# A change to a kernel

A Trainium2 kernel in raw Bass. Each change is traced through the code before it is run; then its result is given, and at the end why.

## The inputs

From the reference program:

~~~python
kernel_name = 'mk_flamingo_gated_d2_seqx_r8_9feb47'
~~~

The reference program's inputs, by name, type and shape:

~~~text
x: float32 [128, 64, 128]
ctx_768: float32 [128, 64, 96]
g_xattn: float32 [2]
g_ffn: float32 [2]
L0_xattn_wq: float32 [128, 128]
L0_xattn_bq: float32 [128]
L0_xattn_wk: float32 [96, 128]
L0_xattn_bk: float32 [128]
L0_xattn_wv: float32 [96, 128]
L0_xattn_bv: float32 [128]
L0_xattn_wo: float32 [128, 128]
L0_xattn_bo: float32 [128]
L0_ffn_proj_w: float32 [6, 128]
L0_ffn_anchors: float32 [6, 6]
L0_ffn_routing_temp: float32 []
L0_ffn_w1: float32 [6, 128, 64]
L0_ffn_w2: float32 [6, 64, 128]
L1_xattn_Wq: float32 [128, 128]
L1_xattn_bq: float32 [128]
L1_xattn_Wk: float32 [96, 128]
L1_xattn_bk: float32 [128]
L1_xattn_Wv: float32 [96, 128]
L1_xattn_bv: float32 [128]
L1_ffn_Wg: float32 [128, 8]
L1_ffn_W1: float32 [8, 128, 256]
L1_ffn_W2: float32 [8, 128, 256]
L1_ffn_W3: float32 [8, 256, 128]
~~~

## The kernel

This version passes the check below. Parts that the changes do not touch are left out, as marked.

~~~python
from contextlib import ExitStack
import concourse.bass as bass
from concourse import mybir
ALU = mybir.AluOpType
ACT = mybir.ActivationFunctionType
F32 = mybir.dt.float32
BF16 = mybir.dt.bfloat16
I32 = mybir.dt.int32
U32 = mybir.dt.uint32
AX_X = mybir.AxisListType.X
P = 128
B, S, D = 128, 64, 128
DC = 96
TILES = B * S // P
GT = 4
G = TILES // GT
GB = GT * P // S
# ... lines 18 to 24 stand in the diff
E1, HID1 = 8, 256
TP = 2 * P
ROW = D + 2
REGION = B * S + TP
MAX_TILES = B * S // TP
DTILES = 2 * B * S // TP + E1 - 1
DUMMY_TILES = E1 - 1
EPS = 1e-5
SCALE0 = float(DH) ** -0.5
SCALE1 = float(D) ** -0.5
QUANT_TEMP = 0.3
FAR = 1e30
def static(t):
    return isinstance(t, int)
# ... lines 39 to 47 left out
def wait_alone(eng, semaphore, value):
    eng.wait_ge(semaphore, value)
    eng.nop(nofuse=True)
def inverse_deviation(pool, stats, minus_half, rstd, rstd_step, g):
    pool.tensor_scalar(rstd, stats[:, :, 1], EPS, None, ALU.add).then_inc(rstd_step, 1)
    wait_alone(pool, rstd_step, 2 * g + 1)
    pool.tensor_tensor(rstd, rstd, minus_half, ALU.pow).then_inc(rstd_step, 1)
class Shared:
    pass
def load_constants(nc, sb, psum, sem, c, a, X, dispatch):
# ... lines 58 to 64 left out
    c.tile_number = sb("tile_number", [1, DTILES], F32)
    c.ctxT = [sb(f"ctxT{i}", [DC, GW], F32) for i in range(2)]
    c.loaded = [sem(f"loaded{i}") for i in range(2)]
    c.minus_half = sb("minus_half", [P, GT], F32)
# ... lines 69 to 76 stand in the diff
    c.gates_in = sb("gates_in", [P, 4], F32)
    c.gates = sb("gates", [P, 4], F32)
    c.wq0 = sb("wq0", [D, D], F32)
    c.wk0 = sb("wk0", [DC, D], F32)
# ... lines 81 to 105 left out
    c.bv1_rows = sb("bv1_rows", [P, D], F32)
    c.out_bias1 = sb("out_bias1", [P, D], F32)
    c.w_route1 = sb("w_route1", [D, E1], F32)
    c.w12 = sb("w12", [D, E1, 2, HID1], F32)
# ... lines 110 to 118 stand in the diff
    loads = sem("loads")
    tanh_done = sem("tanh_done")
    gated = sem("gated")
    bias_mm = sem("bias_mm")
# ... lines 123 to 125 left out
    def spread(ap, n):
        return ap.rearrange("(a n) -> a n", a=1).broadcast_to([P, n])
    now = [
        (c.ident[:], a["const_ident"]),
        (c.gates_in[:, 0:2], spread(a["g_xattn"], 2)), (c.gates_in[:, 2:4], spread(a["g_ffn"], 2)),
        (c.wk0[:], a["L0_xattn_wk"]), (c.wq0[:], a["L0_xattn_wq"]), (c.wv0[:], a["L0_xattn_wv"]),
        (c.head_of_group[:], a["const_head_of_group"]), (c.head_cols_f[:], a["const_head_cols"]),
        *[(dst[half:half + D // 2, :], a[name].rearrange("(h r) -> r h", h=2))
# ... lines 134 to 140 stand in the diff
        (c.expert_cols_f[:], a["const_expert_cols"].rearrange("p (c n) -> p c n", c=C0)),
        (c.expert_number[:], spread(a["const_expert_number"], E1)),
        (c.anchors[:].rearrange("p e d -> p (e d)"), spread(a["L0_ffn_anchors"].rearrange("e d -> (e d)"), E0 * E0)),
        (c.temp_in[:], spread(a["L0_ffn_routing_temp"], 1)),
# ... lines 145 to 159 left out
    with nc.Block() as block:
        @block.sync
        def _(sp):
            for g in range(2):
                load_group(sp, c, a, X, g, g)
# ... lines 165 to 168 left out
        def _(pool):
            pool.memset(c.parts[:], 0.0)
# ... lines 171 to 175 left out
        @block.vector
        def _(dve):
            for v in c.v_heads:
                dve.memset(v[:], 0.0)
# ... lines 180 to 186 stand in the diff
            dve.tensor_scalar(c.bo0_gated[:], c.bo0_rows[:], c.gates[:, 0:1], None, ALU.mult).then_inc(gated, 1)
            dve.wait_ge(bias_mm, 2)
            dve.tensor_copy(c.w_route0[:], bank[:, 256:256 + E0])
            dve.wait_ge(gated, 2)
            dve.tensor_tensor(c.out_bias0[:], bank[:, 0:D], c.bo0_gated[:], ALU.add)
        @block.tensor
        def _(pe):
            pe.wait_ge(loads, 16 * len(now))
            pe.transpose(bank[:, 256:256 + E0], c.w_route0_in[:], c.ident[0:E0, 0:E0]).then_inc(bias_mm, 1)
# ... lines 196 to 198 left out
def load_group(sp, c, a, X, g, par):
    sp.dma_start(X[:, bass.ts(g, GT), :],
                 a["x"].rearrange("(t b) s d -> (b s) t d", b=2)[:, bass.ts(g, GT), :]).then_inc(c.loaded[par], 16)
    sp.dma_start(c.ctxT[par][:], a["ctx_T"][:, bass.ts(g, GW)]).then_inc(c.loaded[par], 16)
# ... lines 203 to 208 left out
def later_constants(dve, c, dispatch):
    dve.wait_ge(c.later_loads, 16 * len(c.later))
    dve.tensor_copy(c.earlier[:], c.earlier_f[:])
    dve.tensor_copy(c.expert_cols[:], c.expert_cols_f[:])
    dve.tensor_scalar(c.temp[:], c.temp_in[:], 0.1, None, ALU.max).then_inc(c.temp_step, 1)
    dve.tensor_scalar(c.w3[:].rearrange("p e b d -> p (e b d)"), c.w3_in[:].rearrange("p e b d -> p (e b d)"),
                      c.gates[:, 3:4], None, ALU.mult)
    dve.wait_ge(c.temp_step, 1)
    dve.reciprocal(c.half_over_temp[:, 0:1], c.temp[:]).then_inc(c.temp_step, 1)
    dve.tensor_scalar(c.w2_0[:].rearrange("p c d -> p (c d)"), c.w2_0_in[:].rearrange("p c d -> p (c d)"),
                      c.gates[:, 2:3], None, ALU.mult)
    dve.tensor_scalar(c.wv1[:], c.wv1_in[:], c.gates[0:DC, 1:2], None, ALU.mult)
    dve.tensor_scalar(c.out_bias1[:], c.bv1_rows[:], c.gates[:, 1:2], None, ALU.mult)
    dve.wait_ge(c.temp_step, 2)
    dve.tensor_scalar(c.half_over_temp[:, 1:2], c.half_over_temp[:, 0:1], 0.5, None, ALU.mult)
    dve.wait_ge(c.filled, 1)
    dve.tensor_copy(dispatch.fill[:, :, :, D], c.fill_tokens[:])
def attention_of_layer0(nc, sb, psum, sem, c, a, X, dispatch):
# ... lines 227 to 232 stand in the diff
    qT = [sb(f"a_qT{i}", [P, 2, GT, S], F32) for i in range(2)]
    kT = sb("a_kT", [P, 2, GT, S], F32)
# ... lines 235 to 246 stand in the diff
    probsT_bank = psum("a_probsT_bank", [P, 512], F32)
# ... lines 248 to 268 stand in the diff
    def values_of_pairs(par, half, u, at):
        to = c.v_heads[par][half].rearrange("p b (m u) w -> p u (b m) w", u=2)[:, u, :, 2 * DH * u + at:2 * DH * u + at + DH]
        return to, prep[half].rearrange("p (n u w) -> p u n w", u=2, w=DH)[:, u]
    def tile_now(t, lag):
        return None if static(t) and not 0 <= t - lag < TILES else t - lag
    def group_at(g0, more):
        return None if static(g0) and g0 + more >= G else g0 + more
    with nc.Block() as block:
        @block.sync
        def _(sp):
            def load(g, par):
                sp.wait_ge(prep_mm, PREP * (g - 2) + 4)
                load_group(sp, c, a, X, g, par)
# ... lines 282 to 287 left out
        def _(dve):
            def layer_stats(g, par):
                dve.wait_ge(loaded[par], 32 * ((g - par) // 2) + 32)
                if not static(g) or g >= 1:
                    dve.wait_ge(xn_ready, g)
                for j in range(GT):
                    last = dve.bn_stats(stats6[:, j, :], X[:, g * GT + j, :])
                last.then_inc(bn_done, 1)
                wait_alone(dve, bn_done, g + 1)
# ... lines 297 to 310 stand in the diff
                    dve.wait_ge(pv_mm, GT * (g - 1))
                for u in range(2):
                    last = dve.tensor_copy(*values_of_pairs(par, slice(S, P), u, DH))
                last.then_inc(v_odd_ev, 1)
            def step(t, u, g0):
                if static(t) and t == TILES:
                    later_constants(dve, c, dispatch)
                n, m = tile_now(t, 0), tile_now(t, 2)
                if m is not None:
                    dve.wait_ge(exp_done, m + 1)
                    dve.reduce_sum(denom[:], probs[u % 2][:].rearrange("p (h k) -> p h k", k=S), AX_X).then_inc(sum_done, 1)
                if n is not None:
                    dve.wait_ge(scores_mm, n + 1)
                    dve.tensor_reduce(neg_max[:], scores[u % 2][:].rearrange("p a (h k) -> p (a h) k", k=S), AX_X,
# ... lines 325 to 359 stand in the diff
                    dve.wait_ge(raw_ready, n + 1)
                    if not static(n) or n >= 1:
                        dve.wait_ge(y_mm, n)
                    dve.tensor_tensor(heads_outT[:], heads_raw[:], pv[:, 1], ALU.mult).then_inc(o_ready, 1)
                if u % GT == 0:
# ... lines 365 to 393 stand in the diff
                                   c.out_bias0[:].unsqueeze(1).broadcast_to([P, GT, D]), ALU.add).then_inc(bias_added, 1)
            def spread_k(g, par):
                wait_alone(pool, prep_ev, PREP * g + 2)
                if not static(g) or g >= 2:
                    wait_alone(pool, scores_mm, GT * (g - 1))
                for j in range(4):
                    last = pool.tensor_scalar(keys_of_head(par, j), kT[:],
                                              c.head_of_group[:, j:j + 1], None, ALU.mult)
                last.then_inc(k_heads_ready, 1)
            def step(t, u, g0):
                if u % GT == 0:
                    g = group_at(g0, 2)
                    if g is not None:
                        deviation(g)
                if u % GT == 1:
                    g = group_at(g0, 1)
                    if g is not None:
                        spread_k(g, (u // GT + 1) % 2)
                    g = group_at(g0, 2)
# ... lines 413 to 415 left out
            add_bias(0)
            deviation(1)
            add_bias(1)
            loop_steps(pool, 2 * GT, TILES // (2 * GT) - 2, LAST, step)
# ... lines 420 to 425 stand in the diff
                    act.copy(xnT[:], prep[:]).then_inc(prep_ev, 1)
                elif k == 1:
                    if not static(g) or g >= 1:
                        act.wait_ge(k_heads_ready, g)
                    for h in range(2):
                        last = act.activation(kT[:, h], prep[:, bass.ts(h, GW // 2)], ACT.Identity,
                                              bias=c.bk0[:, h:h + 1])
                    last.then_inc(prep_ev, 1)
                elif k == 2:
                    if not static(g) or g >= 2:
                        act.wait_ge(scores_mm, GT * (g - 1))
                    for h in range(2):
                        last = act.activation(qT[par][:, h], prep[:, bass.ts(h, GW // 2)], ACT.Identity,
                                              bias=c.bq0[:, h:h + 1])
                    last.then_inc(prep_ev, 1)
                else:
                    if not static(g) or g >= 2:
                        act.wait_ge(pv_mm, GT * (g - 1))
                    for u in range(2):
                        last = act.copy(*values_of_pairs(par, slice(0, S), u, 0))
                    last.then_inc(prep_ev, 1)
            def step(t, u, g0):
                n = tile_now(t, 1)
                if n is not None:
                    act.wait_ge(sub_mm, n + 1)
                    if not static(n) or n >= 2:
                        act.wait_ge(pT_mm, 2 * n - 2)
                    act.activation(probs[(u + 1) % 2][:], scores[(u + 1) % 2][:].rearrange("p a n -> p (a n)"), ACT.Exp,
                                   scale=SCALE0).then_inc(exp_done, 1)
                def keep_transposed(n, half):
                    act.wait_ge(pT_mm, 2 * n + 1 + half)
                    if half == 0 and (not static(n) or n >= 2):
                        act.wait_ge(pv_mm, n - 1)
                    act.copy(probsT[u % 2][:, half * HU // 2:(half + 1) * HU // 2, :].rearrange("p u q -> p (u q)"),
                             probsT_bank[:]).then_inc(pT_ev, 1)
                g = group_at(g0, 1)
                if u % GT == 0 and g is not None:
                    evacuate(g, (u // GT + 1) % 2, 0)
                if tile_now(t, 2) is not None:
                    keep_transposed(t - 2, 0)
                n = tile_now(t, 3)
                if n is not None:
# ... lines 468 to 470 left out
                    act.copy(heads_raw[:], pv[:, 0]).then_inc(raw_ready, 1)
                g = group_at(g0, 1)
                if g is not None:
                    for k in PREP_AT[u % GT]:
# ... lines 475 to 490 stand in the diff
            def prepare(g, par, k):
                if k == 0:
                    if not static(g) or g >= 1:
                        pe.wait_ge(prep_ev, PREP * g)
                        pe.wait_ge(v_odd_ev, g)
                    pe.wait_ge(xn_ready, g + 1)
                    for j in range(GT):
                        last = pe.transpose(prep[:, bass.ts(j, P)], xn[:, j, :], c.ident[:])
                else:
                    pe.wait_ge(prep_ev, PREP * g + k)
                if k == 1:
                    pe.wait_ge(loaded[par], 32 * ((g - par) // 2) + 32)
                if k in (1, 2):
                    w, src = ((c.wk0, ctxT[par]), (c.wq0, xnT))[k - 1]
                    for h in range(2):
                        for odd in range(2):
                            last = pe.matmul(prep[S * odd:S * odd + S, bass.ts(h, GW // 2)], w[:, bass.ts(h, D // 2)],
                                             src[:].rearrange("p (t b q) -> p b t q", b=2, q=S)[:, odd],
                                             start=True, stop=True)
                if k == 3:
                    for b in range(GB):
                        for odd in range(2):
                            last = pe.matmul(prep[S * odd:S * odd + S, bass.ts(b, D // 2)], ctxT[par][:, bass.ts(b, S)],
                                             c.wv0[:].rearrange("p (u h w) -> p h u w", h=2, w=DH)[:, odd],
                                             start=True, stop=True)
                last.then_inc(prep_mm, 1)
            def step(t, u, g0):
                n = tile_now(t, 0)
                if n is not None:
# ... lines 520 to 522 left out
                    if tile == 0:
                        pe.wait_ge(prep_ev, PREP * g0 + 3)
                        pe.wait_ge(k_heads_ready, g0 + 1)
                    for h in range(2):
                        for s in range(2):
                            for b in range(2):
                                rows_in = slice(S * b + 32 * s, S * b + 32 * s + 32)
                                last = pe.matmul(scores[u % 2][S * b:S * b + S, s, bass.ts(h, 4 * S)],
                                                 qT[par][rows_in, h, tile, :],
                                                 k_heads[par][rows_in, tile, h].rearrange("p j k -> p (j k)"),
                                                 start=(h == 0), stop=True, skip_group_check=True)
                    last.then_inc(scores_mm, 1)
# ... lines 535 to 542 stand in the diff
                if u % GT == 0 and g is not None:
                    prepare(g, (u // GT + 1) % 2, 0)
# ... lines 545 to 551 stand in the diff
                def transpose_probs(half):
                    for k in range(HU // 2):
                        last = pe.transpose(probsT_bank[:, bass.ts(k, P)],
                                            probs[u % 2][:, bass.ts(half * HU // 2 + k, P)], c.ident[:])
                    last.then_inc(pT_mm, 1)
                n = tile_now(t, 2)
                if n is not None:
                    pe.wait_ge(exp_done, n + 1)
                    if not static(n) or n >= 1:
                        pe.wait_ge(pT_ev, 2 * n)
# ... lines 562 to 585 stand in the diff
                    for k in PREP_AT[u % GT]:
                        prepare(g, (u // GT + 1) % 2, k)
                n = tile_now(t, 2)
# ... lines 589 to 595 stand in the diff
                    if tile_now(t, 4) is not None:
                        pe.wait_ge(x_updated, t - 3)
                    pe.transpose(rows_ps, parts[:], c.ident_bf[:]).then_inc(rows_mm, 1)
            for k in range(PREP):
                prepare(0, 0, k)
            loop_steps(pe, 2 * GT, TILES // (2 * GT) - 2, LAST, step)
# ... lines 602 to 612 left out
class LayerNorm:
    def __init__(self, name, sb, sem, c, X, own_rows=True, eps_on_vector=False):
        self.c, self.X = c, X
# ... lines 616 to 620 left out
        self.stats = sb(f"{name}_stats", [P, GT, 2], F32)
        self.rstd = sb(f"{name}_rstd", [P, GT], F32)
        self.minus_mean = sb(f"{name}_minus_mean", [P, GT], F32)
        self.offset_ready = sem(f"{name}_offset_ready")
        if own_rows:
            self.xn = sb(f"{name}_xn", [P, GT, D], F32)
        self.bn_done, self.stats_done = sem(f"{name}_bn_done"), sem(f"{name}_stats_done")
        self.rstd_step, self.xn_ready = sem(f"{name}_rstd_step"), sem(f"{name}_xn_ready")
# ... lines 629 to 632 left out
    def tile_statistics(self, dve, g, j):
        dve.bn_stats(self.stats6[:, j, :], self.X[:, g * GT + j, :]).then_inc(self.bn_done, 1)
    def aggregate(self, dve, g):
        if not static(g) or g >= 1:
            dve.wait_ge(self.xn_ready, g)
        wait_alone(dve, self.bn_done, GT * (g + 1))
        for j in range(GT):
            last = dve.bn_aggr(self.stats[:, j, :], self.stats6[:, j, :])
        last.then_inc(self.aggregated if self.eps_on_vector else self.stats_done, 1)
    def add_eps(self, dve, g):
        dve.wait_ge(self.aggregated, g + 1)
        dve.tensor_scalar(self.variance[:], self.stats[:, :, 1], EPS, None, ALU.add).then_inc(self.stats_done, 1)
    def deviation(self, pool, g):
        wait_alone(pool, self.stats_done, g + 1)
        if self.eps_on_vector:
            pool.tensor_tensor(self.rstd[:], self.variance[:], self.c.minus_half[:], ALU.pow).then_inc(self.rstd_step, 2)
            return
        inverse_deviation(pool, self.stats[:], self.c.minus_half[:], self.rstd[:], self.rstd_step, g)
    def rows(self, dve, g, transposed):
        dve.wait_ge(self.rstd_step, 2 * g + 2)
# ... lines 653 to 657 left out
        last.then_inc(self.xn_ready, 1)
    def offset(self, dve, g):
        dve.wait_ge(self.rstd_step, 2 * g + 2)
        if not static(g) or g >= 1:
            dve.wait_ge(self.xn_ready, g)
        dve.scalar_tensor_tensor(out=self.minus_mean[:], in0=self.stats[:, :, 0], scalar=-1.0, in1=self.rstd[:],
                                 op0=ALU.mult, op1=ALU.mult).then_inc(self.offset_ready, 1)
    def rows_on_scalar(self, act, g, out):
        act.wait_ge(self.offset_ready, g + 1)
        for j in range(GT):
            last = act.activation(out[:, j, 0:D], self.X[:, g * GT + j, :], ACT.Identity,
                                  bias=self.minus_mean[:, j:j + 1], scale=self.rstd[:, j:j + 1])
        last.then_inc(self.xn_ready, 1)
class TopTwo:
    def __init__(self, name, sb, sem, c, experts, weighed, logits=None):
# ... lines 673 to 692 left out
    def choose(self, dve, g, meanwhile=None):
# ... lines 694 to 702 left out
        dve.tensor_tensor(self.gap[:], self.sorted[:, :, 0], self.sorted[:, :, 1], ALU.subtract).then_inc(self.gap_ready, 1)
# ... lines 704 to 712 left out
    def gap_tanh(self, act, g):
        act.wait_ge(self.gap_ready, g + (2 if self.e < 8 else 1))
        act.activation(self.tanh[:], self.gap[:], ACT.Tanh, scale=0.5).then_inc(self.tanh_ready, 1)
    def shares(self, dve, g, p1, p2):
        dve.wait_ge(self.tanh_ready, g + 1)
        dve.tensor_scalar(p1, self.tanh[:], 0.5, 0.5, ALU.mult, ALU.add).then_inc(self.op_done, 1)
        dve.tensor_scalar(p2, self.tanh[:], -0.5, 0.5, ALU.mult, ALU.add).then_inc(self.op_done, 1)
    def weigh(self, dve, g):
        dve.wait_ge(self.op_done, self.ops * g + 6)
        dve.tensor_tensor(self.first, self.first, self.wide(self.p1), ALU.mult).then_inc(self.op_done, 1)
        dve.tensor_tensor(self.second, self.second, self.wide(self.p2), ALU.mult).then_inc(self.op_done, 1)
        dve.wait_ge(self.op_done, self.ops * g + 8)
        dve.tensor_tensor(self.weights[:], self.first, self.second, ALU.add).then_inc(self.op_done, 1)
def mixture_of_layer0(nc, sb, psum, sem, c, X):
    ln = LayerNorm("b", sb, sem, c, X)
# ... lines 728 to 744 left out
    spread_mm, y_mm, x_updated = sem("b_spread_mm"), sem("b_y_mm"), sem("b_x_updated")
    weighted_ready = sem("b_weighted")
    LAG = 3
    with nc.Block() as block:
# ... lines 749 to 757 left out
        def _(dve):
            def route(n):
                dve.wait_ge(q_ready, n + 1)
                dve.tensor_tensor(q_anchor[:], q[:].unsqueeze(2).broadcast_to([P, GT, E0, E0]),
                                  c.anchors[:].unsqueeze(1).broadcast_to([P, GT, E0, E0]), ALU.mult).then_inc(dot_step, 1)
# ... lines 763 to 765 left out
                dve.tensor_scalar(top.logits[:, :, 0:E0], dot[:], float(E0), c.half_over_temp[:, 1:2], ALU.subtract,
                                  ALU.mult).then_inc(dot_step, 1)
# ... lines 768 to 785 left out
            def weigh_hidden(n, par, k):
                dve.wait_ge(spread_mm, C0 * n + k + 1)
# ... lines 788 to 790 left out
                dve.tensor_tensor(weighted[par][:, k, :], hidden[par][:, k, :], spread[(C0 * par + k) % 2][:],
                                  ALU.mult).then_inc(weighted_ready, 1)
            def step(g, par):
# ... lines 794 to 822 left out
                if n is not None:
                    dve.wait_ge(y_mm, n + 1)
                    dve.tensor_tensor(X[:, bass.ts(n, GT), :], y[:].rearrange("p (t d) -> p t d", t=GT),
                                      X[:, bass.ts(n, GT), :], ALU.add).then_inc(x_updated, 1)
# ... lines 827 to 830 left out
        def _(act):
            def normalise(n):
                if not static(n) or n >= 1:
                    act.wait_ge(xn_transposed, n)
                ln.rows_on_scalar(act, n, ln.xn)
# ... lines 836 to 840 left out
            def step(g, par):
                m, n = group_now(g, 1), group_now(g, 2)
                if m is not None:
# ... lines 844 to 846 left out
                    act.activation(q[:].rearrange("p t e -> p (t e)"), z[:, 0:GT * E0], ACT.Tanh,
                                   scale=1.0 / QUANT_TEMP).then_inc(q_ready, 1)
                    gelu(m, 1 - par, 0)
                if n is not None:
                    act.wait_ge(w_mm, n + 1)
                    if not static(n) or n >= 1:
                        act.wait_ge(spread_mm, C0 * n)
                    act.copy(w_rows[:], w_rows_ps).then_inc(w_ready, 1)
# ... lines 855 to 858 left out
                if w is not None:
# ... lines 860 to 863 left out
                    act.copy(xnT[par][:], tr[:]).then_inc(xT_ready, 1)
# ... lines 865 to 868 left out
        def _(pe):
            def spread_weights(n, par, k):
                if k == 2 or not static(n) or n >= 1:
                    pe.wait_ge(weighted_ready, C0 * n + k - 1)
                pe.matmul(spread[(C0 * par + k) % 2][:], c.expert_cols[:, k, :], w_rows[:],
                          start=True, stop=True).then_inc(spread_mm, 1)
# ... lines 875 to 879 left out
            def step(g, par):
# ... lines 881 to 914 left out
                if w is not None:
                    pe.wait_ge(ln.xn_ready, w + 1)
# ... lines 917 to 926 left out
class Dispatch:
    def __init__(self, nc, sb, sem):
        self.rows = nc.dram_tensor("sorted_rows", (E1 * REGION + DUMMY_TILES * TP, ROW), F32).ap()
# ... lines 930 to 936 left out
        self.tiles = sb("plan_tiles", [1, E1], F32)
# ... lines 938 to 978 left out
def attention_and_routing_of_layer1(nc, sb, psum, sem, c, a, X, dispatch, out):
    ln = LayerNorm("c", sb, sem, c, X, eps_on_vector=True)
# ... lines 981 to 985 left out
    neg_max = sb("c_neg_max", [P, GT], F32)
    shifted = sb("c_shifted", [P, GT, S], F32)
    probs = c.probs1
    probsT = sb("c_probsT", [P, GT, P], F32)
    values = c.values1
    rec = sb("c_rec", [P, GT], F32)
# ... lines 992 to 1001 left out
    rec_done, x_updated = sem("c_rec_done"), sem("c_x_updated")
    ln2 = LayerNorm("r", sb, sem, c, X, own_rows=False, eps_on_vector=True)
# ... lines 1004 to 1019 left out
    with nc.Block() as block:
        @block.sync
        def _(sp):
            def load(g, par):
                if not static(g) or g >= 2:
                    sp.wait_ge(ctx_transposed, g - 1)
                sp.dma_start(ctx_in[par][:],
                             a["ctx_768"].rearrange("(t b) s d -> (b s) t d", b=2)[:, bass.ts(g, GT), :]).then_inc(loaded[par], 16)
# ... lines 1028 to 1063 left out
        def _(dve):
            def places(r, par):
                dve.wait_ge(ranks_mm, r + 1)
                dve.wait_ge(next_row_done, r + 1)
                dve.tensor_tensor(place[:], ranks[:, 0:GT * E1].rearrange("p (t e) -> p t e", e=E1),
                                  dispatch.next_row[:].unsqueeze(1).broadcast_to([P, GT, E1]), ALU.add).then_inc(place_step, 1)
# ... lines 1070 to 1072 left out
                dve.tensor_tensor(picked[:], top.picks[:], place[:].unsqueeze(1).broadcast_to([P, 2, GT, E1]),
                                  ALU.mult).then_inc(place_step, 1)
# ... lines 1075 to 1078 left out
            def step(g, par):
# ... lines 1080 to 1085 left out
                if n is not None:
                    dve.wait_ge(out_mm, n + 1)
                    dve.reciprocal(rec[:].rearrange("p (a b) -> p a b", a=2),
                                   out_bank[:, :, D:2 * (D + 1):D + 1]).then_inc(rec_done, 1)
                    next_tile()
                    dve.wait_ge(rec_done, n + 1)
# ... lines 1092 to 1096 left out
                if n is not None:
# ... lines 1098 to 1104 left out
                    dve.tensor_tensor(shifted[:], s_bank[:, 0:GT * S].rearrange("p (t k) -> p t k", k=S),
                                      neg_max[:].unsqueeze(2).broadcast_to([P, GT, S]), ALU.add).then_inc(shifted_ready, 1)
# ... lines 1107 to 1147 left out
                if n is not None:
# ... lines 1149 to 1151 left out
                    dve.tensor_tensor(values[1 - par][:, :, 0:D], v_bank[:].rearrange("p (t d) -> p t d", t=GT),
                                      c.out_bias1[:].unsqueeze(1).broadcast_to([P, GT, D]), ALU.add).then_inc(v_ready, 1)
# ... lines 1154 to 1162 left out
        def _(act):
            def step(g, par):
                r = group_now(g, 4)
                if r is not None:
                    act.wait_ge(ln2.xn_ready, r + 1)
                    act.copy(send[par][1][:, :, 0:D], send[par][0][:, :, 0:D]).then_inc(second_row_ready, 1)
# ... lines 1169 to 1171 left out
                    act.copy(xrT[:], tr[:]).then_inc(xrT_ready, 1)
                n = group_now(g, 2)
                if n is not None:
# ... lines 1175 to 1177 left out
                    for b in range(2):
                        half = slice(S * b, S * b + S)
# ... lines 1180 to 1182 left out
                if m is not None:
# ... lines 1184 to 1186 left out
                    act.activation(qT[:], q_bank[:], ACT.Identity, bias=c.bq1[:, 0:1]).then_inc(q_ready, 1)
                w = group_now(g, 0)
                if w is not None:
# ... lines 1190 to 1192 left out
                    act.copy(xnT[:], tr[:]).then_inc(xT_ready, 1)
                if m is not None:
                    act.wait_ge(k_mm, m + 1)
                    act.activation(kT[:], k_bank[:], ACT.Identity, bias=c.bk1[:, 0:1]).then_inc(k_ready, 1)
                if r is not None:
                    top.gap_tanh(act, r)
                if n is not None:
# ... lines 1200 to 1202 left out
                    act.copy(probsT[:].rearrange("p t q -> p (t q)"), pT_bank[:]).then_inc(pT_ready, 1)
                if w is not None:
# ... lines 1205 to 1207 left out
                    act.copy(ctxT[:], tr[0:DC, :]).then_inc(ctxT_ready, 1)
# ... lines 1209 to 1215 left out
        def _(pe):
            def scores(n):
# ... lines 1218 to 1227 left out
            def step(g, par):
# ... lines 1229 to 1243 left out
                if r is not None:
                    pe.wait_ge(ln2.xn_ready, r + 1)
# ... lines 1246 to 1268 left out
                if w is not None:
                    pe.wait_ge(ln.xn_ready, w + 1)
# ... lines 1271 to 1283 left out
                if r is not None:
                    pe.wait_ge(chosen_ready, r + 1)
                    pe.matmul(ranks, c.earlier[:], chosen[:].rearrange("p t e -> p (t e)"), start=True, stop=False,
                              skip_group_check=True)
# ... lines 1288 to 1316 left out
def mixture_of_layer1(nc, sb, psum, sem, c, X, dispatch, out):
    KH = HID1 // P
    HT = TP // P
    rows = [sb(f"d_rows{i}", [P, HT, ROW], F32) for i in range(4)]
# ... lines 1321 to 1336 left out
    with nc.Block() as block:
        @block.sync
        def _(sp):
# ... lines 1340 to 1348 left out
            def load_pair(g):
                if g >= 4:
                    sp.wait_ge(summed, g - 3)
                sp.dma_start(pair[g % 4][:], dispatch.contributions[0:2 * B * S, :].rearrange("(t p k) d -> p t k d", p=P, k=2)
                             [:, bass.ts(g, GT)]).then_inc(pair_loaded[g % 4], 16)
# ... lines 1354 to 1374 left out
        def _(dve):
            def step(t, u):
# ... lines 1377 to 1383 left out
                if m is not None:
# ... lines 1385 to 1388 left out
                    dve.tensor_tensor(hidden[1 - u % 2][:].rearrange("p k n -> p (k n)"), silu[1 - u % 2][:],
                                      v_bank[1 - u % 2][:], ALU.mult).then_inc(h_ready, 1)
# ... lines 1391 to 1402 left out
            for g in range(G):
                both = pair[g % 4]
                dve.wait_ge(pair_loaded[g % 4], 16 * (g // 4) + 16)
                dve.tensor_tensor(X[:, bass.ts(g, GT), :], X[:, bass.ts(g, GT), :], both[:, :, 0], ALU.add).then_inc(first_added, 1)
                dve.wait_ge(first_added, g + 1)
                dve.tensor_tensor(X[:, bass.ts(g, GT), :], X[:, bass.ts(g, GT), :], both[:, :, 1], ALU.add).then_inc(summed, 1)
        @block.scalar
        def _(act):
            def step(t, u):
# ... lines 1412 to 1417 left out
                if n is not None:
# ... lines 1419 to 1421 left out
                    act.copy(w12[u % 2][:], c.w12[:, bass.ds(e, 1)].rearrange("d a i h -> d (a i h)")).then_inc(w12_ready, 1)
                    if not static(n) or n >= 4:
                        act.wait_ge(y_mm, n - 3)
                    act.copy(w3[u][:], c.w3[:, bass.ds(e, 1)].rearrange("p a b d -> p (a b d)")).then_inc(w3_ready, 1)
            tile_steps(act, LAG, step)
            for g in range(G):
                act.wait_ge(summed, g + 1)
                act.dma_start(out.rearrange("(t p) d -> p t d", p=P)[:, bass.ts(g, GT), :],
                              X[:, bass.ts(g, GT), :]).then_inc(stored, 16)
        @block.tensor
        def _(pe):
            def step(t, u):
# ... lines 1434 to 1446 left out
                if n is not None:
# ... lines 1448 to 1450 left out
                    for h in range(HT):
                        last = pe.transpose(tr[u % 2][:, bass.ts(h, P)], rows[u][:, h, 0:D], c.ident[:])
                    last.then_inc(x_transposed, 1)
                w = pair_tile(t, 2)
                if w is not None:
# ... lines 1456 to 1460 left out
                    for h in range(HT):
                        for k in range(KH):
                            last = pe.matmul(y[q][:, bass.ts(h, D)], hidden[q][:, k, bass.ts(h, P)], w3[(u + 2) % 4][:, bass.ts(k, D)],
# ... lines 1464 to 1466 left out
def build(nc, a, out):
    with ExitStack() as ctx:
        def sb(name, shape, dt):
            return ctx.enter_context(nc.sbuf_tensor(name, shape, dt))
        def sem(name):
            return ctx.enter_context(nc.semaphore(name))
        X = sb("X", [P, TILES, D], F32)
        c = Shared()
        dispatch = Dispatch(nc, sb, sem)
        with ExitStack() as pctx:
            load_constants(nc, sb, lambda n, s, d: pctx.enter_context(nc.psum_tensor(n, s, d)), sem, c, a, X, dispatch)
        for phase, args in ((attention_of_layer0, (c, a, X, dispatch)), (mixture_of_layer0, (c, X)),
                            (attention_and_routing_of_layer1, (c, a, X, dispatch, out)),
                            (mixture_of_layer1, (c, X, dispatch, out))):
# ... lines 1481 to 1485 left out
        "L0_xattn_bv", "L0_xattn_wo", "L0_xattn_bo", "L0_ffn_proj_w", "L0_ffn_anchors", "L0_ffn_routing_temp",
        "L0_ffn_w1", "L0_ffn_w2", "L1_xattn_Wq", "L1_xattn_bq", "L1_xattn_Wk", "L1_xattn_bk", "L1_xattn_Wv",
        "L1_xattn_bv", "L1_ffn_Wg", "L1_ffn_W1", "L1_ffn_W2", "L1_ffn_W3"]
def shape_constants():
# ... lines 1490 to 1500 stand in the diff
                                  + np.arange(2)).astype(np.float32),
            "const_places": (2 * (np.arange(TILES)[None, None, :] * P + part[:, None, None])
                             + np.arange(2)[None, :, None]).astype(np.float32),
            "const_tile_sizes": (np.arange(MAX_TILES)[None, :] * TP).astype(np.float32),
            "const_up_to": np.tril(np.ones((E1, E1), np.float32))[None],
            "const_tile_number": np.arange(DTILES)[None, :].astype(np.float32),
            "const_expert_number": np.arange(E1).astype(np.float32)}
def kernel(**inputs):
    import numpy as np
# ... lines 1510 to 1512 left out
    arrays = {n: np.ascontiguousarray(inputs[n]) for n in _INS}
    place = np.arange(D).reshape(2, 2, GT, DH)
    of_place = place.transpose(1, 0, 2, 3).reshape(D)
    for n in ("L0_xattn_wq", "L0_xattn_wk", "L0_xattn_bq", "L0_xattn_bk"):
        arrays[n] = np.ascontiguousarray(arrays[n][..., of_place])
    arrays["L0_ffn_routing_temp"] = arrays["L0_ffn_routing_temp"].reshape(1)
    arrays["ctx_T"] = np.ascontiguousarray(arrays["ctx_768"].reshape(B * S, DC).T)
    arrays.update(shape_constants())
    aps = {n: nc.dram_tensor(f"in_{n}", v.shape, mybir.dt.from_np(v.dtype), kind="ExternalInput").ap()
           for n, v in arrays.items()}
    out = nc.dram_tensor("out_x", (B * S, D), F32, kind="ExternalOutput").ap()
    build(nc, aps, out)
    r = run_bass_kernel_spmd(nc, [{f"in_{n}": v for n, v in arrays.items()}], core_ids=[0])
    return r.results[0]["out_x"].reshape(B, S, D)
~~~

## The check

Each version is built for the chip and then run in the instruction-level simulator with its race detector on. The run must end, and the outputs must be finite and agree with the reference within bounds. A version can fail by a data race, a semaphore race, a deadlock, NaN or inf, wrong values, a read of memory that it has not written, or a refusal by the build. The simulator fills memory that was never written with NaN and refuses most reads of bytes that still belong to an earlier tile.

## Change 1, to the kernel above

~~~diff
--- before.py
+++ after.py
@@ -18,7 +18,6 @@
 GW = GT * P
 H, DH = 16, 8
 HU = H // 2
-REC = 64
 STRIP = 32
 E0, HID0 = 6, 64
 C0 = E0 * HID0 // P
@@ -69,8 +68,8 @@
     c.ident = sb("ident", [P, P], F32)
     c.ident_bf = sb("ident_bf", [P, P], BF16)
     c.head_of_group = sb("head_of_group", [P, 4], F32)
-    c.head_cols_f = sb("head_cols_f", [2 * H, H * S], F32)
-    c.head_cols = sb("head_cols", [2 * H, H * S], BF16)
+    c.head_cols_f = sb("head_cols_f", [2 * STRIP, HU * S], F32)
+    c.head_cols = sb("head_cols", [2 * STRIP, HU * S], BF16)
     c.expert_cols_f = sb("expert_cols_f", [3 * E0, C0, P], F32)
     c.expert_cols = sb("expert_cols", [3 * E0, C0, P], BF16)
     c.expert_number = sb("expert_number", [P, E1], F32)
@@ -110,9 +109,7 @@
     c.w3_in = sb("w3_in", [P, E1, HID1 // P, D], F32)
     c.w3 = sb("w3", [P, E1, HID1 // P, D], F32)
     c.v_heads = [sb(f"v_heads{i}", [P, GB, HU, STRIP], F32) for i in range(2)]
-    c.parts = sb("parts", [P, REC + 3 * H], BF16)
-    c.head_rows_f = sb("head_rows_f", [P, P], F32)
-    c.head_rows = sb("head_rows", [P, P], BF16)
+    c.parts = sb("parts", [P, 2 * STRIP], BF16)
     c.probs1 = sb("probs1", [P, GT, P], F32)
     c.values1 = [sb(f"values1_{i}", [P, GT, D + 1], F32) for i in range(2)]
     bank = psum("constants_bank", [P, 512], F32)
@@ -134,7 +131,6 @@
           for dst, name in ((c.bk0, "L0_xattn_bk"), (c.bq0, "L0_xattn_bq")) for half in (0, D // 2)],
         (c.wo0_in[:], a["L0_xattn_wo"]),
         (c.bv0[:], column(a["L0_xattn_bv"])), (c.bo0_rows[:], spread(a["L0_xattn_bo"], D)),
-        (c.head_rows_f[REC:REC + 3 * H, :], a["const_head_rows"]),
         (c.w_route0_in[:], a["L0_ffn_proj_w"]),
     ]
     c.later = [
@@ -180,7 +176,6 @@
             dve.wait_ge(loads, 16 * len(now))
             dve.tensor_copy(c.bv0_wide[:], c.bv0[:, 0:1].broadcast_to([D, P])).then_inc(bv_wide_done, 1)
             dve.tensor_copy(c.head_cols[:], c.head_cols_f[:])
-            dve.tensor_copy(c.head_rows[REC:REC + 3 * H, :], c.head_rows_f[REC:REC + 3 * H, :])
             dve.tensor_copy(c.ident_bf[:], c.ident[:])
             dve.wait_ge(tanh_done, 1)
             dve.tensor_scalar(c.wo0[:], c.wo0_in[:], c.gates[:, 0:1], None, ALU.mult).then_inc(gated, 1)
@@ -227,6 +222,7 @@
     stats6 = sb("a_stats6", [P, GT, 6], F32)
     stats = sb("a_stats", [P, GT, 2], F32)
     rstd = sb("a_rstd", [P, GT], F32)
+    minus_mean = sb("a_minus_mean", [P, GT], F32)
     xn = sb("a_xn", [P, GT, D], F32)
     xnT = sb("a_xnT", [D, GW], F32)
     ctxT, loaded = c.ctxT, c.loaded
@@ -235,12 +231,11 @@
     k_heads = [sb(f"a_k_heads{i}", [P, GT, 2, 4, S], F32) for i in range(2)]
     neg_max = sb("a_neg_max", [P, H], F32)
     parts = c.parts
-    rows = sb("a_rows", [REC + 3 * H, P], BF16)
+    rows = sb("a_rows", [2 * STRIP, P], BF16)
     probs = [sb(f"a_probs{i}", [P, H * S], F32) for i in range(2)]
     probsT = [sb(f"a_probsT{i}", [P, HU, P], F32) for i in range(2)]
     denom = sb("a_denom", [P, H], F32)
-    rec = sb("a_rec", [P, H], F32)
-    rec_rest = sb("a_rec_rest", [P, H], F32)
+    rec = [sb(f"a_rec{i}", [P, H, DH], F32) for i in range(2)]
     heads_raw = sb("a_heads_raw", [P, P], F32)
     heads_outT = sb("a_heads_outT", [P, P], F32)
     scores = [psum(f"a_scores{i}", [P, 2, 512], F32) for i in range(2)]
@@ -248,21 +243,23 @@
     prep = psum("a_prep", [P, 512], F32)
     small = psum("a_small", [P, 512], F32)
     pv = psum("a_pv", [P, 2, P], F32)
+    max_parts = parts[:].rearrange("p (s a h) -> p s a h", s=2, h=HU)
+    max_by_bank = neg_max[:].rearrange("p (s h) -> p s h", s=2)
     y = small[:, 0:D]
-    rows_ps = small[0:REC + 3 * H, D:D + P // 2].bitcast(BF16)
-    bn_done, stats_done = sem("a_bn_done"), sem("a_stats_done")
+    rows_ps = small[0:2 * STRIP, D:D + P // 2].bitcast(BF16)
+    bn_done, stats_done, offset_ready = sem("a_bn_done"), sem("a_stats_done"), sem("a_offset_ready")
     rstd_step, xn_ready, bias_added = sem("a_rstd_step"), sem("a_xn_ready"), sem("a_bias_added")
     prep_mm, prep_ev, v_odd_ev = sem("a_prep_mm"), sem("a_prep_ev"), sem("a_v_odd_ev")
     k_heads_ready = sem("a_k_heads")
     scores_mm, max_done, part1_done, parts_ready = sem("a_scores_mm"), sem("a_max"), sem("a_part1"), sem("a_parts")
-    sum_done, rec_done, rec1_done = sem("a_sum"), sem("a_rec_done"), sem("a_rec1")
-    rest_done, rec2_done, raw_ready = sem("a_rest"), sem("a_rec2"), sem("a_raw_ready")
+    sum_done, rec_done, raw_ready = sem("a_sum"), sem("a_rec_done"), sem("a_raw_ready")
     rows_mm, rows_ready, sub_mm, exp_done = sem("a_rows_mm"), sem("a_rows_ready"), sem("a_sub_mm"), sem("a_exp")
     pT_mm, pT_ev = sem("a_pT_mm"), sem("a_pT_ev")
     pv_mm, spread_mm, o_ready = sem("a_pv_mm"), sem("a_spread_mm"), sem("a_o_ready")
     y_mm, x_updated = sem("a_y_mm"), sem("a_x_updated")
     PREP = 4
     PREP_AT = ((1,), (2,), (3,), ())
+    NORMALISE_AT = ((), (0,), (1,), (2, 3))
     LAST = TILES + 4
     def keys_of_head(par, j):
         return k_heads[par][:, :, :, j, :].rearrange("p t h k -> p h t k")
@@ -297,14 +294,6 @@
                 for j in range(GT):
                     last = dve.bn_aggr(stats[:, j, :], stats6[:, j, :])
                 last.then_inc(stats_done, 1)
-            def layer_norm(g):
-                dve.wait_ge(rstd_step, 2 * g + 2)
-                if not static(g) or g >= 1:
-                    dve.wait_ge(prep_mm, PREP * (g - 1) + 1)
-                for j in range(GT):
-                    last = dve.tensor_scalar(xn[:, j, :], X[:, g * GT + j, :], stats[:, j, 0:1], rstd[:, j:j + 1],
-                                             ALU.subtract, ALU.mult)
-                last.then_inc(xn_ready, 1)
             def v_odd(g, par):
                 dve.wait_ge(prep_mm, PREP * g + 4)
                 if not static(g) or g >= 2:
@@ -325,35 +314,22 @@
                                       ALU.max, negate=True).then_inc(max_done, 1)
                 if m is not None:
                     dve.wait_ge(sum_done, m + 1)
-                    dve.reciprocal(rec[:], denom[:]).then_inc(rec_done, 1)
-                if (n is not None or m is not None) and (not static(t) or t >= 1):
-                    dve.wait_ge(rows_mm, t)
-                if n is not None:
+                    if not static(m) or m >= 2:
+                        dve.wait_ge(spread_mm, m - 1)
+                    dve.reciprocal(rec[u % 2][:], denom[:].unsqueeze(2).broadcast_to([P, H, DH])).then_inc(rec_done, 1)
+                if n is not None:
+                    if not static(n) or n >= 1:
+                        dve.wait_ge(rows_mm, n)
                     dve.wait_ge(max_done, n + 1)
-                    dve.tensor_copy(parts[:, 0:H], neg_max[:]).then_inc(part1_done, 1)
-                if m is not None:
-                    dve.wait_ge(rec_done, m + 1)
-                    dve.tensor_copy(parts[:, REC:REC + H], rec[:]).then_inc(rec1_done, 1)
-                if n is not None:
+                    dve.tensor_copy(max_parts[:, :, 0], max_by_bank).then_inc(part1_done, 1)
                     dve.wait_ge(part1_done, n + 1)
-                    last = dve.tensor_tensor(parts[:, H:2 * H], neg_max[:], parts[:, 0:H], ALU.subtract)
-                if m is not None:
-                    dve.wait_ge(rec1_done, m + 1)
-                    dve.tensor_tensor(rec_rest[:], rec[:], parts[:, REC:REC + H], ALU.subtract).then_inc(rest_done, 1)
+                    dve.tensor_tensor(max_parts[:, :, 1], max_by_bank, max_parts[:, :, 0], ALU.subtract).then_inc(parts_ready, 1)
                 w = tile_now(t, 4)
                 if w is not None:
                     if u % GT == 0:
                         dve.wait_ge(bias_added, g0)
                     dve.wait_ge(y_mm, w + 1)
                     dve.tensor_tensor(X[:, w, :], y, X[:, w, :], ALU.add).then_inc(x_updated, 1)
-                if m is not None:
-                    dve.wait_ge(rest_done, m + 1)
-                    dve.tensor_copy(parts[:, REC + H:REC + 2 * H], rec_rest[:]).then_inc(rec2_done, 1)
-                    dve.wait_ge(rec2_done, m + 1)
-                    last = dve.tensor_tensor(parts[:, REC + 2 * H:REC + 3 * H], rec_rest[:], parts[:, REC + H:REC + 2 * H],
-                                             ALU.subtract)
-                if n is not None or m is not None:
-                    last.then_inc(parts_ready, 1)
                 n = tile_now(t, 3)
                 if n is not None:
                     dve.wait_ge(spread_mm, n + 1)
@@ -365,29 +341,26 @@
                     g = group_at(g0, 2)
                     if g is not None:
                         layer_stats(g, (u // GT) % 2)
-                if u % GT == 1:
-                    g = group_at(g0, 2)
-                    if g is not None:
-                        layer_norm(g)
                 if u % GT == 2:
                     g = group_at(g0, 1)
                     if g is not None:
                         v_odd(g, (u // GT + 1) % 2)
             layer_stats(0, 0)
-            layer_norm(0)
             layer_stats(1, 1)
             dve.wait_ge(prep_ev, 2)
             for j in range(4):
                 last = dve.tensor_scalar(keys_of_head(0, j), kT[:], c.head_of_group[:, j:j + 1], None, ALU.mult)
             last.then_inc(k_heads_ready, 1)
             v_odd(0, 0)
-            layer_norm(1)
             loop_steps(dve, 2 * GT, TILES // (2 * GT) - 2, LAST, step)
         @block.gpsimd
         def _(pool):
             def deviation(g):
                 wait_alone(pool, stats_done, g + 1)
                 inverse_deviation(pool, stats[:], c.minus_half[:], rstd[:], rstd_step, g)
+                wait_alone(pool, rstd_step, 2 * g + 2)
+                pool.scalar_tensor_tensor(out=minus_mean[:], in0=stats[:, :, 0], scalar=-1.0, in1=rstd[:],
+                                          op0=ALU.mult, op1=ALU.mult).then_inc(offset_ready, 1)
             def add_bias(g):
                 wait_alone(pool, xn_ready, g + 1)
                 pool.tensor_tensor(X[:, bass.ts(g, GT), :], X[:, bass.ts(g, GT), :],
@@ -420,6 +393,16 @@
             later_zeros(pool, c, dispatch)
         @block.scalar
         def _(act):
+            def normalise(g, tiles):
+                if tiles[0] == 0:
+                    act.wait_ge(offset_ready, g + 1)
+                    if not static(g) or g >= 1:
+                        act.wait_ge(prep_mm, PREP * (g - 1) + 1)
+                for j in tiles:
+                    last = act.activation(xn[:, j, :], X[:, g * GT + j, :], ACT.Identity,
+                                          bias=minus_mean[:, j:j + 1], scale=rstd[:, j:j + 1])
+                if tiles[-1] == GT - 1:
+                    last.then_inc(xn_ready, 1)
             def evacuate(g, par, k):
                 act.wait_ge(prep_mm, PREP * g + k + 1)
                 if k == 0:
@@ -475,16 +458,18 @@
                         evacuate(g, (u // GT + 1) % 2, k)
                 if tile_now(t, 2) is not None:
                     keep_transposed(t - 2, 1)
-                if not static(t) or t < TILES + 2:
+                if tile_now(t, 0) is not None:
                     act.wait_ge(rows_mm, t + 1)
                     if not static(t) or t >= 1:
-                        if tile_now(t, 1) is not None:
-                            act.wait_ge(sub_mm, t)
-                        if tile_now(t, 3) is not None:
-                            act.wait_ge(spread_mm, t - 2)
+                        act.wait_ge(sub_mm, t)
                     act.copy(rows[:], rows_ps).then_inc(rows_ready, 1)
+                g = group_at(g0, 2)
+                if g is not None and NORMALISE_AT[u % GT]:
+                    normalise(g, NORMALISE_AT[u % GT])
+            normalise(0, range(GT))
             for k in range(PREP):
                 evacuate(0, 0, k)
+            normalise(1, range(GT))
             loop_steps(act, 2 * GT, TILES // (2 * GT) - 2, LAST, step)
         @block.tensor
         def _(pe):
@@ -535,8 +520,8 @@
                 n = tile_now(t, 1)
                 if n is not None:
                     pe.wait_ge(rows_ready, n + 1)
-                    for half in range(2):
-                        last = pe.matmul(scores[(u + 1) % 2][:, half, :], rows[0:2 * H, :], c.head_cols[:, bass.ts(half, 512)],
+                    for s in range(2):
+                        last = pe.matmul(scores[(u + 1) % 2][:, s, :], rows[bass.ts(s, STRIP), :], c.head_cols[bass.ts(s, STRIP), :],
                                          start=False, stop=True, skip_group_check=True)
                     last.then_inc(sub_mm, 1)
                 g = group_at(g0, 1)
@@ -545,7 +530,7 @@
                 n = tile_now(t, 4)
                 if n is not None:
                     pe.wait_ge(o_ready, n + 1)
-                    pe.wait_ge(rows_ready, min(t, TILES + 2) if static(t) else t)
+                    pe.wait_ge(rows_ready, min(t, TILES) if static(t) else t)
                     if not static(n) or n >= 1:
                         pe.wait_ge(x_updated, n)
                     pe.matmul(y, heads_outT[:], c.wo0[:], start=True, stop=True).then_inc(y_mm, 1)
@@ -562,24 +547,24 @@
                     transpose_probs(0)
                 n = tile_now(t, 3)
                 if n is not None:
-                    pe.wait_ge(rows_ready, n + 3)
+                    pe.wait_ge(rec_done, n + 1)
                     if not static(n) or n >= 1:
                         pe.wait_ge(o_ready, n)
-                    pe.matmul(pv[:, 1], c.head_rows[REC:REC + 3 * H, :], rows[REC:REC + 3 * H, :], start=True,
-                              stop=True).then_inc(spread_mm, 1)
+                    pe.transpose(pv[:, 1], rec[(u + 1) % 2][:].rearrange("p h d -> p (h d)"), c.ident[:]).then_inc(spread_mm, 1)
                     pe.wait_ge(pT_ev, 2 * n + 2)
                     v_par = ((u + 5) % 8 // GT) % 2
                     if (u + 5) % GT == 0:
                         g = g0 + (u % GT - 3) // GT
                         pe.wait_ge(prep_ev, PREP * g + 4)
                         pe.wait_ge(v_odd_ev, g + 1)
-                    for k in range(HU):
-                        strip = slice(STRIP * (k // 2), STRIP * (k // 2) + STRIP)
+                    for odd in range(2):
                         for b in range(2):
                             batch = 2 * ((u + 5) % GT) + b
-                            last = pe.matmul(pv[strip, 0, bass.ts(b, S)], c.v_heads[v_par][:, batch, k, :],
-                                             probsT[(u + 1) % 2][:, k, bass.ts(b, S)], start=(k % 2 == 0 and b == 0),
-                                             stop=(k % 2 == 1), skip_group_check=True)
+                            for strip in range(HU // 2):
+                                k = 2 * strip + odd
+                                last = pe.matmul(pv[bass.ts(strip, STRIP), 0, bass.ts(b, S)], c.v_heads[v_par][:, batch, k, :],
+                                                 probsT[(u + 1) % 2][:, k, bass.ts(b, S)], start=(odd == 0 and b == 0),
+                                                 stop=(odd == 1), skip_group_check=True)
                     last.then_inc(pv_mm, 1)
                 g = group_at(g0, 1)
                 if g is not None:
@@ -589,7 +574,7 @@
                 if n is not None:
                     pe.wait_ge(pT_ev, 2 * n + 1)
                     transpose_probs(1)
-                if not static(t) or t < TILES + 2:
+                if tile_now(t, 0) is not None:
                     pe.wait_ge(parts_ready, t + 1)
                     if not static(t) or t >= 1:
                         pe.wait_ge(rows_ready, t)
@@ -1490,11 +1475,12 @@
     import numpy as np
     part = np.arange(P)
     head_of_group = ((part[:, None] % 32) // DH == np.arange(4)[None, :]).astype(np.float32)
-    head_cols = np.tile(np.repeat(np.eye(H, dtype=np.float32), S, axis=1), (2, 1))
-    head_rows = np.tile(np.repeat(np.eye(H, dtype=np.float32), DH, axis=1), (3, 1))
+    head_cols = np.tile(np.repeat(np.eye(HU, dtype=np.float32), S, axis=1), (STRIP // HU, 1))
+    head_cols[2 * HU:] = 0.0
+    head_cols = np.tile(head_cols, (2, 1))
     expert_cols = np.tile(np.repeat(np.eye(E0, dtype=np.float32), HID0, axis=1), (3, 1))
     return {"const_ident": np.eye(P, dtype=np.float32), "const_head_of_group": head_of_group,
-            "const_head_cols": head_cols, "const_expert_cols": expert_cols, "const_head_rows": head_rows,
+            "const_head_cols": head_cols, "const_expert_cols": expert_cols,
             "const_first_row": (np.arange(E1) * REGION).astype(np.float32),
             "const_earlier": np.triu(np.ones((P, P), np.float32), 1),
             "const_fill_tokens": (2 * B * S + np.arange(E1 + DUMMY_TILES)[None, :, None] * TP + 2 * part[:, None, None]
~~~

### Trace

1. Inventory, in diff order.
   - `REC` is dropped.
   - `head_cols_f` and `head_cols` go from [32,1024] to [64,512].
   - `parts` becomes [128,64] bf16. `head_rows_f` and `head_rows` go, with their load and copy.
   - `minus_mean` is added. `rows` becomes [64,128]. `rec` becomes two [128,16,8] buffers. `rec_rest` goes.
   - Views `max_parts` and `max_by_bank` are added, and `rows_ps` has 64 partitions.
   - Semaphore `offset_ready` is added. `rec1`, `rest` and `rec2` go.
   - Vector: `layer_norm` is removed, the reciprocal writes `rec[u % 2]`, and parts hold the maxima only.
   - Pool: `deviation` also makes `minus_mean`.
   - Scalar: `normalise` is added and the rows copy runs only for t < 64.
   - Tensor: the subtraction uses 32-row strips, the spread is a transpose of `rec`, and the PV loop is reordered.
   - Host constants are reshaped.

2. Constants. `np.tile(repeat(eye(8),64,axis=1),(4,1))` is [32,512], rows 16 to 31 are zeroed, and doubling gives [64,512], which equals the buffer. The load wait uses `len(now)`, so the dropped DMA is counted correctly. Space shrinks by more than `rec` adds, so no sum is needed.

3. Are all 64 columns of `parts` written? `max_parts` is [P,2,4,8]; only a=0 and a=1 are written in the steps. Columns a=2,3 stay zero from `pool.memset(c.parts[:], 0.0)`, in an earlier block. They meet zero rows of `head_cols`. No NaN enters here.

4. Head order. `neg_max` comes from `"p a (h k) -> p (a h) k"`, index 8·bank+h. `max_by_bank` splits it as (s h), and transposed row 32s+8a+h meets `head_cols` row 32s+8a+h, which is one on columns 64h to 64h+63. Bank s receives its own eight maxima, high part plus remainder, as before.

5. The strip matmuls have K=32 at partitions 0 and 32 on both operands. Do two row tiles share a bank? They write `scores[..][:, 0]` and `[:, 1]`, 512 fp32 each, hence different banks. The Trainium skill's PSUM page warns only of different row tiles in one bank. The neighbouring score matmuls of tile t use the other `scores` buffer. `start=False` adds where the score matmuls set the bits.

6. `parts` counts. Vector at n waits `rows_mm >= n`, so tiles 0 to n-1 are transposed before overwrite. Tile 0 needs none; at n=30 it needs 30. `part1_done` guards the read of the high part and `max_done` guards `neg_max`. `parts_ready` rises once per tile and PE waits t+1 for t<64. All totals end at 64.

7. `rows` and `rows_ps`. Scalar waits `rows_mm >= t+1` and `sub_mm >= t`, so the subtraction of tile t-1 has read `rows`. The dropped `spread_mm` wait belonged to a reader that no longer exists. PE waits `rows_ready >= t` before the next transpose into the bank. For y at t=64 to 67 it waits min(t,64)=64, reachable. The y read is guarded by `x_updated >= t-3` for transposes, and `x_updated >= n` for y matmuls.

8. `rec` buffers. Vector at step t writes `rec[u%2]` for m=t-2. PE at step t reads `rec[(u+1)%2]` for n=t-3, which Vector wrote at step t-1: same parity. PE waits `rec_done >= n+1`. Overwriting for m waits `spread_mm >= m-1`, so tile m-2 is transposed: m=2 needs 1, m=63 needs 62. That spread is in PE step t-1, before the scores of step t which Vector has already awaited, so no cycle in the loop. At t=65, m=63 needs PE step 64, whose inputs are `rec_done` 62 and `o_ready` 61, both earlier Vector steps. It ends.

9. `denom`: its read by the reciprocal is no longer followed by a wait on `rec_done`. Could the next `reduce_sum` overwrite it first? Both run on Vector, whose queue is strict FIFO, and this is a write after a read; the hazard measured in the Trainium skill's VectorE page is read after write. In steps with a new n, the `max_done` and `part1_done` waits also lie between, and part1 is issued after the reciprocal. In the tail (t=64 to 65) only the reading order of one pipeline remains, together with the awaited `raw_ready` and `spread_mm` chain. This is a small remaining risk rather than a demonstrated race.

10. `probs` reuse: exp of tile t-1 overwrites tile t-3. The Vector sum of t-3 is awaited by `sum_done` in step t-1, before `parts_ready` t, then `rows_mm`, `rows_ready`, `sub_mm` t, then exp. The chain survives the removed waits.

11. Spread. `pe.transpose(pv[:, 1], rec...)` takes [128,128] fp32 and gives rows 8h+d, the order the old `head_rows` gave. `o_ready >= n` covers the Vector read, and the Scalar read through `raw_ready`. Vector still reads it only after `raw_ready`, with its `spread_mm` wait.

12. PV order. odd=0,b=0 starts strips 0 to 3; each start clears only its own 32-partition quadrant. odd=0,b=1 finds clear bits and overwrites columns 64 to 127. odd=1 adds to both. Would another strip's start erase strip 0? The zero region is bank × written quadrants, so no. The printed score matmuls already start partitions 0-63 and 64-127 separately in one bank before accumulating. All PV matmuls use the full row range and distinct column strips.

13. Layer norm on Scalar. The formula is rstd·x + (−mean·rstd), correct. Pool waits `rstd_step >= 2g+2` before reading `rstd`, then increments `offset_ready`. Scalar waits `offset_ready >= g+1`, which covers both operands and, through `stats_done`, the loaded X. `xn` reuse waits `prep_mm >= 4(g-1)+1`.

14. Can `minus_mean` or `rstd` be overwritten early? deviation(g) needs `stats_done` g+1, and `layer_stats(g)` waits `xn_ready >= g`, the end of normalise(g-1). That closes `stats` and `stats6` as well. Adding the bias to X also waits `xn_ready >= g+1`.

15. Deadlock in the prologue. Vector stats 0, Pool deviation 0 (its call stands in left-out lines), Scalar normalise 0, then `xn_ready` 1 frees stats 1 and PE prepare 0. Scalar evacuates k=0 to 3, then normalise(1) needs offset 2 and `prep_mm` 1. Pool add_bias(1) follows at `xn_ready` 2. No circle.

16. Deadlock in the loop. For g0=2, Vector makes stats(4) at u%4=0 with `xn_ready` 4, given at the end of Scalar's previous group. Pool does deviation(4), then spread_k(3) before add_bias(4) blocks until Scalar's u%4=3. Nobody needs Pool in between: `k_heads_ready` 4 is already given. PE prepare(4,0) at the next u%4=0 waits `xn_ready` 5, from Scalar's preceding step. Tail g0=14 gives g=16, hence None.

17. Legality. Activation with per-partition bias and scale matches the later `rows_on_scalar`. `pool.scalar_tensor_tensor` touches SBUF only; the Trainium skill does not say whether Pool takes this form, so a little refusal risk stays.

18. Weighing: every new buffer has a closing wait. The riskiest new access is `rec[u % 2]`, closed by `dve.wait_ge(spread_mm, m - 1)` and `pe.wait_ge(rec_done, n + 1)`. Remaining doubts are the `denom` overwrite and the Pool instruction. The forecast is that it will pass.

Verdict before the run: it passes the check (chance of passing: 85 in 100).

### Result

The version was refused by the build.

~~~text
ValueError: I-933: Engine Pool is invalid for TensorScalarPtr instruction. Must be DVE. A scalar_tensor_tensor runs only on the Vector engine (DVE), and the compiler refuses the program. Use nc.vector.scalar_tensor_tensor
  line 1467, in build: phase(nc, lambda n, s, d: own.enter_context(nc.sbuf_tensor(n, s, d)),
  line 356, in attention_of_layer0: @block.gpsimd
  line 388, in _: deviation(0)
  line 362, in deviation: pool.scalar_tensor_tensor(out=minus_mean[:], in0=stats[:, :, 0], scalar=-1.0, in1=rstd[:],
~~~

## Trying a fix

Step 17 named this risk: Pool cannot take `pool.scalar_tensor_tensor`, called by `deviation(0)` and added by the change. `minus_mean` needs forms that Pool already runs, `tensor_scalar` and `tensor_tensor`, with a counted wait between them. Every other printed `scalar_tensor_tensor` is on Vector.

~~~diff
--- before.py
+++ after.py
@@ -359,7 +359,8 @@
                 wait_alone(pool, stats_done, g + 1)
                 inverse_deviation(pool, stats[:], c.minus_half[:], rstd[:], rstd_step, g)
+                pool.tensor_scalar(minus_mean[:], stats[:, :, 0], -1.0, None, ALU.mult).then_inc(offset_ready, 1)
                 wait_alone(pool, rstd_step, 2 * g + 2)
-                pool.scalar_tensor_tensor(out=minus_mean[:], in0=stats[:, :, 0], scalar=-1.0, in1=rstd[:],
-                                          op0=ALU.mult, op1=ALU.mult).then_inc(offset_ready, 1)
+                wait_alone(pool, offset_ready, 2 * g + 1)
+                pool.tensor_tensor(minus_mean[:], minus_mean[:], rstd[:], ALU.mult).then_inc(offset_ready, 1)
             def add_bias(g):
                 wait_alone(pool, xn_ready, g + 1)
@@ -396,5 +397,5 @@
             def normalise(g, tiles):
                 if tiles[0] == 0:
-                    act.wait_ge(offset_ready, g + 1)
+                    act.wait_ge(offset_ready, 2 * g + 2)
                     if not static(g) or g >= 1:
                         act.wait_ge(prep_mm, PREP * (g - 1) + 1)
~~~

Both replacement instructions use forms that Pool already runs in `inverse_deviation`. `offset_ready` now rises twice per group, so Pool waits for 2g+1 before the product and Scalar for 2g+2 before normalising. The early write to `minus_mean` follows `stats_done`, hence `xn_ready >= g`, so the previous readers are finished. No buffer is added. The refusal came at build time, so a fault in the rest of the large change could still show; the printed waits reveal none. Chance of passing: 84 in 100.

The patched version failed with a data race.

~~~text
RaceCondition: Single-core race (core 0)
WRITE(a_denom) without proper synchronization with prior op READ(a_denom) which is DVE instruction #622, but this WRITE is only synchronized with DVE instructions through #621.
Prior Instruction I-896 : DVE Reciprocal wait:S[a_spread_mm]>=61 out=[dt.float32@a_rec0_set:[[128, 128], [1, 128]]] in=[dt.float32@a_denom_set:[[16, 128], [1, 16], [0, 8]]]  update:S[a_rec_done]++1
Current Instruction I-905 : DVE TensorReduce wait:S[a_exp]>=64 out=[dt.float32@a_denom_set:[[16, 128], [1, 16]]] in=[dt.float32@a_probs1_set:[[1024, 128], [64, 16], [1, 64]]] op=AluOpType.add axis=AxisListType.X  update:S[a_sum]++1
~~~

### A second try, on top of the first

The refusal is gone; another fault that it hid now shows, the `denom` doubt of step 9. Prior I-896 is the reciprocal of m=62 in step 64: its wait `a_spread_mm` >= 61 is m-1. Current I-905 waits `a_exp` >= 64, so it is `reduce_sum` of m=63 in step 65. It is known to follow Vector only through #621, while the read is #622. Up to step 63 the `part1_done` wait, after the reciprocal, closes this overwrite; with no new n it is absent. The change dropped the wait on `rec_done` that stood here before. A repair needs Vector to know that m reciprocals are complete before it writes `denom` for m. `neg_max` needs nothing: `scores_mm` n+1 follows `parts_ready` n through PE.

~~~diff
--- before.py
+++ after.py
@@ -308,4 +308,6 @@
                 if m is not None:
                     dve.wait_ge(exp_done, m + 1)
+                    if not static(m) or m >= 1:
+                        dve.wait_ge(rec_done, m)
                     dve.reduce_sum(denom[:], probs[u % 2][:].rearrange("p (h k) -> p h k", k=S), AX_X).then_inc(sum_done, 1)
                 if n is not None:
~~~

Before the sum of m, exactly m reciprocals have been issued on Vector, so `rec_done >= m` means that all of them have read `denom`. For m=63 that covers m=62. The awaited increments come from earlier instructions of the same queue, so no circle can form, and no count changes. The same slip was sought in `neg_max`, `parts`, `probs` and `rec`, and their waits hold. A fault in a later phase could still be hidden, which is the main doubt. Chance of passing: 88 in 100.

The patched version passed the check.

The run confirms that Pool builds `tensor_scalar` and `tensor_tensor`, and that the `rec_done` wait clears the race; the patched version was not run on a chip. Both faults are cured. Only the sum of m=63 needs the new wait; earlier sums are already covered. The first try's "the printed waits reveal none" is false: a wait was missing between the reciprocal of step 64 and the sum of step 65.

## Why change 1 failed

The engine rule comes from the build: a `scalar_tensor_tensor` runs on Vector alone. Before the change, Vector normalised directly from `stats` and `rstd`, so Pool needed no such product.

The second rule comes from the race run: the check wants a compute instruction's write to wait for the completion of the earlier reads of the same bytes by compute instructions, or for a completion ordered after them, also on one engine, where an explicit drain between the two serves as well. The old waits on `rec_done` gave it in every step with an m. After the change only steps with a new n had one.

On a chip. The build refuses this version, so no program exists and nothing reaches a chip.

The trace in hindsight. Step 17 left the engine question as "a little refusal risk", and step 18 forecast a pass. The printed code gave a warning: `LayerNorm.offset(self, dve, g)` computes the same product with `dve.scalar_tensor_tensor`, although its input `rstd` comes from Pool, and the printed Pool arithmetic uses `tensor_scalar` and `tensor_tensor`. That is strong evidence, not proof.

Step 9 saw the `denom` overwrite but passed it as a small risk. It argued from strict FIFO order and left the tail on a vague chain. In step 64 the waits that follow the reciprocal of m=62 include `spread_mm` and `raw_ready` of tile 61 and `y_mm` of tile 60, and none of them depends on that reciprocal. Neither does the wait for `exp_done` 64 in step 65.

To carry over. When a change moves arithmetic to another engine, check each instruction form against that engine as well as its operands' memory; a form that the kernel issues only on Vector deserves this question first. When a change drops a wait, check the first and last steps of the pipeline, where the waits of other stages that covered for it are absent.
